# A change to a kernel

A Trainium2 kernel in raw Bass. Each change is traced through the code before it is run; then its result is given, and at the end why.

## The inputs

From the reference program:

~~~python
kernel_name = 'mk_conv_attn_hybrid_d4_conv_nhwc128_r2_65a61b'
~~~

The reference program's inputs, by name, type and shape:

~~~text
x: float32 [2, 32, 32, 64]
L0_conv_w_in: float32 [256, 64]
L0_conv_conv_w: float32 [128, 1, 3, 3]
L0_conv_conv_b: float32 [128]
L0_conv_x_proj_w: float32 [4, 40, 128]
L0_conv_dt_w: float32 [4, 128, 8]
L0_conv_dt_b: float32 [4, 128]
L0_conv_A_logs: float32 [512, 16]
L0_conv_Ds: float32 [512]
L0_conv_ln_w: float32 [128]
L0_conv_ln_b: float32 [128]
L0_conv_w_out: float32 [64, 128]
L1_conv_Wf: float32 [64, 64]
L1_conv_bf: float32 [64]
L1_conv_Wi: float32 [64, 64]
L1_conv_bi: float32 [64]
L1_conv_Wd: float32 [64, 64]
L1_conv_bd: float32 [64]
L1_conv_A_real: float32 [32, 7, 7]
L1_conv_A_imag: float32 [32, 7, 7]
L1_conv_B_real: float32 [32, 7, 7]
L1_conv_B_imag: float32 [32, 7, 7]
L2_attn_w_in: float32 [384, 64]
L2_attn_w_out: float32 [64, 128]
L2_attn_b_out: float32 [64]
L2_attn_ln_w: float32 [64]
L2_ffn_router_w: float32 [64, 8]
L2_ffn_router_b: float32 [8]
L2_ffn_expert_w: float32 [8, 64, 64]
L2_ffn_expert_b: float32 [8, 64]
L3_attn_v_matrix: float32 [4, 8, 1, 64, 64]
L3_attn_q_matrix: float32 [4, 8, 1, 64, 64]
L3_ffn_sigma: float32 [16]
L3_ffn_phi: float32 [2048, 16]
L3_ffn_M_u: float32 [4, 3, 64, 64]
L3_ffn_M_phi_plus: float32 [4, 16, 64, 64]
L3_ffn_M_phi_minus: float32 [4, 16, 64, 64]
L3_ffn_log_weights: float32 [4]
L3_ffn_gumbel: float32 [4]
~~~

## The kernel

This version passes the check below. Parts that the changes do not touch are left out, as marked.

~~~python
from contextlib import ExitStack
import numpy as np
import concourse.bass as bass
from concourse import mybir
F32 = mybir.dt.float32
F32R = mybir.dt.float32r
ALU = mybir.AluOpType
ACT = mybir.ActivationFunctionType
AX = mybir.AxisListType
ADD, SUB, MUL, MAX, MIN = ALU.add, ALU.subtract, ALU.mult, ALU.max, ALU.min
P = 128
B, H, W, C = 2, 32, 32, 64
L = H * W
HALF = L // 2
DI, NS, RANK = 128, 16, 8
DIRS = (1, 2, 3, 0)
ND = len(DIRS)
BLOCKS = ND * B
UNITS = BLOCKS * NS
PAIRS = UNITS // 2
C2 = C // 2
KK = 49
HEADS, DH = 4, 32
TILES = 8
UN = TILES * B
E = 8
LAYERS, LH = 4, 8
KF = 16
TAPS = 3
TOE = 2 * HALF + 1
SPANS = ((0, 64), (64, 128), (128, 256), (256, 512))
LOG_RATE_MAX, STEP_MIN = 69.0, 1e-28
_o = 0
CONST = {}
# ... lines 35 to 38 left out
NCONST = _o
NFIRST = CONST["low"][1]
V_CONVB, V_D, V_LNW, V_LNB, V_BF, V_BI, V_BD, V_BOUT, NVEC = 0, 1, 5, 6, 7, 9, 11, 13, 14
R_LNW, R_RB, R_LW, R_GU, NROW = 0, 64, 72, 76, 80
STEPS = {
# ... lines 44 to 51 left out
def wait(engine, sem, value):
    if isinstance(value, int) and value <= 0:
        return
    engine.wait_ge(sem, value)
def program(nc, x_cm, consts, vec, rows, w_in, conv_w, w_dt, w_bc, par, w_out, w_gate, ab, dft,
            w_qv, w_k, w_attn, w_router, w_expert, b_expert, v_t, q_t, phi, sigma, m_phi, m_u, out):
    with ExitStack() as ctx:
        def sb(name, shape, dtype=F32):
            return ctx.enter_context(nc.sbuf_tensor(name, shape, dtype))
        sems = {}
        def sig(name):
            if name not in sems:
                sems[name] = ctx.enter_context(nc.semaphore(name))
            return sems[name]
        steps_made = {engine: 0 for engine in STEPS}
        def step_of(name):
            return next((engine, names.index(name) + 1) for engine, names in STEPS.items() if name in names)
        def reach(name):
            engine, value = step_of(name)
            steps_made[engine] += 1
            assert steps_made[engine] == value, name
            return sig(engine + "_steps")
        def after(name):
            engine, value = step_of(name)
            return sig(engine + "_steps"), value
        ps = ctx.enter_context(nc.psum_tensor("ps", [P, 8, HALF], F32))
        def banks(a, n=2):
            return ps[:, a:a + n, :].rearrange("p a n -> p (a n)")
# ... lines 80 to 86 left out
        def con(name):
            return cst[:, CONST[name][0]:CONST[name][1]]
        ident = con("ident")
        sel = sb("sel", [P, NS, P], F32R)
        PAD, FRONT, STACKED = 34 * 34, 22 * DI, 2 * HALF
# ... lines 92 to 94 left out
        AREA = 36 * L - 640
        DECAYS, STATES, PRODS, COPIES = 3, 4, 3, 3
        LAG = 2
        area = sb("area", [P, AREA])
        cut = [0]
        def take(n):
            a = cut[0]
            cut[0] += n
            assert cut[0] <= AREA, cut
            return area[:, a:a + n]
# ... lines 105 to 127 left out
        def c_raw(n):
            return rows_raw if n else y_first[:, 0:HALF]
# ... lines 130 to 156 left out
        cut[0] = KF * TOE + 4 * L
        v_sb = take(LAYERS * 256).rearrange("p (l n) -> p l n", l=LAYERS)
        q_sb = take(LAYERS * 4 * P).rearrange("p (l h m) -> p l h m", l=LAYERS, h=4)
        gates = take(6 * P)
        g_two = take(2 * P).rearrange("p (b m) -> p b m", b=B)
        scaled = area[:, cut[0] - L:cut[0]].rearrange("p (i m) -> p i m", i=8)
        t_sb = ln_q[:, 0:512]
        g_sb, is_sb, u_sb, wt_sb = (ln_q[:, 512 + P * a:512 + P * (a + 1)] for a in range(4))
        cut[0] = later
        w_work = take(2 * 256).rearrange("p (a n) -> p a n", a=2)
# ... lines 167 to 190 left out
        phi_dram = nc.dram_tensor("phi_scaled", [2 * KF, 640], F32)
        c_dram = nc.dram_tensor("c_rows", [BLOCKS, 2, NS, L], F32)
        def chainer(engine, sem):
            count = [0]
            def link(ins, hold=True):
                count[0] += 1
                ins.then_inc(sem, 1)
                if hold:
                    engine.wait_ge(sem, count[0])
            return link
        def block_of(u):
            n, i = divmod(u, NS)
            b, k = image_and_way(n)
            return n, b, k, i
        def image_and_way(n):
            b, at = divmod(n, ND)
            return b, (at + 3 * (b == 0)) % ND
        def half(ap, h):
            return ap[:, h * HALF:(h + 1) * HALF]
        def c_landed(engine, u):
            engine.wait_ge(sig(f"c_in_{u % COPIES}"), 16 * (u // COPIES + 1))
        def scan_order(t, k):
            if k == 3:
                return t
            if k == 1:
                return t[:, ::-1]
            turned = t.rearrange("p (h w) -> p w h", h=H)
            return turned if k == 0 else turned[:, ::-1, ::-1]
        def part(view, k, h):
            return half(view, h) if k % 2 else view[:, 16 * h:16 * h + 16, :]
        def lines(t, k):
            return t if k % 2 else t.rearrange("p (w h) -> p w h", w=W)
        EXTRA = {1: ("spec", 0), 2: ("spec", 1), 3: ("skip", 0), 5: ("var", 0)}
        JOB_BEFORE = {2: ("gate", 0)}
# ... lines 225 to 231 left out
        AIDED = [NS * _n + _i for _n in range(1, BLOCKS)
                 for _i in ((2, 6, 11) if _n < ND else (6, 11) if _n < BLOCKS - 1 else (6, 12))]
        LATE = [NS * _n + _i for _n in range(BLOCKS)
                for _i in ((2, 6, 8, 9, 10, 12) if _n == 0 else (2, 3, 4, 7, 8, 9, 12, 15) if _n < BLOCKS - 1 else (4, 15))]
        SKIP_AT = (8, UNITS // 2 + NS)
# ... lines 237 to 241 left out
        BANK = {turn: 2 * (at % 3) for at, turn in enumerate(slots)}
        BANK["z", 0], BANK["rows", 0], BANK["gate", 1] = 4, 2, 6
        FREED = {"z": "relu_ready", "b": "scanned", "a": "scanned", "soft": "delta_ready", "rows": "rows_rounded", "gate": "z_ready", "spec": "spec_out",
                 "skip": "skip_copied", "var": "var_logged", "proj": "proj_copied"}
        SERVED = {u - 3: turn for u, turn in JOB_BEFORE.items() if u > 2}
        OUT_AT, VAR_AT = BANK["b", UNITS - 3], BANK["b", UNITS - 2]
        def own_drives(u):
            return u - sum(v < u for v in AIDED)
        def drive_pair(u):
            return banks(BANK["b", u])
        def halves(t):
            return t[:, 0:HALF], t[:, HALF:L]
# ... lines 254 to 265 left out
            def pairs(t):
                return t.rearrange("p (r n) -> p r n", r=2)
            f, i, x, v, m, n, lg = (pairs(t) for t in (sp_f, sp_i, sp_x, sp_v, sp_m, sp_n, sp_a))
            def both(t):
                return t.unsqueeze(1).broadcast_to([P, 2, HALF])
            def tt(out, a, b, op, hold=True):
                link(dve.tensor_tensor(out, a, b, op), hold)
            def stt(out, a, scalar, b, op0, op1, hold=True):
                link(dve.scalar_tensor_tensor(out, a, scalar, b, op0, op1), hold)
# ... lines 275 to 330 left out
        def units(t):
            return t.rearrange("p (u c) -> p u c", u=UN)
        def over(t, n):
            return t.unsqueeze(2).broadcast_to([P, t.shape[1], n])
        tok_flat = tok[:].rearrange("p j n -> p (j n)")
        st_sum, st_var, st_rstd, st_dif = (small[:, a:a + UN] for a in (64, 80, 96, 112))
        bn = small[:, 256:352].rearrange("p (u s) -> p u s", u=UN)
        def norm_dve(dve, link, n, src, dst, by_half=None):
            for u in range(UN):
                if by_half and u % (UN // 2) == 0:
                    dve.wait_ge(sig(by_half), 1 + 2 * u // UN)
                ins = dve.bn_stats(bn[:, u, :], units(src)[:, u, :])
            link(ins)
            dve.tensor_tensor(st_sum, bn[:, :, 1], bn[:, :, 4], ADD)
            link(dve.tensor_tensor(st_dif, bn[:, :, 1], bn[:, :, 4], SUB), False)
            link(dve.tensor_tensor(st_var, bn[:, :, 2], bn[:, :, 5], ADD))
            link(dve.tensor_tensor(st_dif, st_dif, st_dif, MUL))
            dve.scalar_tensor_tensor(st_var, st_dif, C / 4, st_var, MUL, ADD).then_inc(sig("norm_var"), 1)
            link(dve.scalar_tensor_tensor(units(ln_c), over(st_sum, C), -0.5, units(src), MUL, ADD))
            dve.wait_ge(sig("norm_rstd"), n)
            for h in range(2):
                own = slice(h * UN // 2, (h + 1) * UN // 2)
                dve.tensor_tensor(units(dst)[:, own, :], units(ln_c)[:, own, :], over(st_rstd[:, own], C),
                                  MUL).then_inc(sig("normed"), 1)
        def norm_act(act, link, n):
            act.wait_ge(sig("norm_var"), n)
            link(act.activation(st_rstd, st_var, ACT.Ln, bias=eps5[:], scale=1.0 / C))
            act.activation(st_rstd, st_rstd, ACT.Exp, scale=-0.5).then_inc(sig("norm_rstd"), 1)
        def filtered(engine, p, g):
            s, t = divmod(g, 2)
            wait(engine, sig("convolved"), 4 * p + g + 1)
            if g == 0:
                wait(engine, sig("mixed"), 2 * p)
            b = 0 if engine is nc.scalar else 1
            dst = filt[64 * s:64 * s + 64, :, b, t * HALF:(t + 1) * HALF].rearrange("p a (y n) -> p y a n", y=2)
            src = ps[64 * b:64 * b + 64, 2 + 2 * (g % 2):4 + 2 * (g % 2), :].rearrange("p y (a n) -> p y a n", a=2)
            if b == 0:
                engine.activation(dst, src, ACT.Copy).then_inc(sig("filtered_0"), 1)
            else:
                engine.tensor_copy(dst, src).then_inc(sig("filtered_1"), 1)
        def filter_loop(engine, split_rows):
            def pair(p, parity, more):
                for g in range(4):
                    filtered(engine, p, g)
                    if more and g < 2:
                        split_rows(2 * p + 2 + g, 1 - parity, g)
            pair(0, 0, True)
            with engine.Fori(0, KF // 4 - 1) as twice:
                pair(2 * twice + 1, 1, True)
                pair(2 * twice + 2, 0, True)
            pair(KF // 2 - 1, 1, False)
        def copy_g(engine, l, copy, src):
            b = 0 if engine is nc.vector else 1
            engine.wait_ge(sig("g_done"), l + 1)
            own = slice(64 * b, 64 * b + 64)
            extra = () if b == 0 else (ACT.Copy,)
            for row in range(2):
                at = slice(64 * row, 64 * row + 64)
                copy(g_two[at, b, at], src[own, own], *extra)
            copy(g_sb[own, own], src[own, own], *extra).then_inc(sig(f"g_ready_{b}"), 1)
        def back(engine):
            engine.wait_ge(sig("mixed"), KF)
            h = 0 if engine is nc.scalar else 1
            dst = y_back[:, h * HALF:(h + 1) * HALF].rearrange("p (g n) -> p g n", n=P)[:, :, ::-1]
            src = ps[:, h, :].rearrange("p (g n) -> p g n", n=P)
            if h == 0:
                engine.activation(dst, src, ACT.Copy).then_inc(sig("back_0"), 1)
            else:
                engine.tensor_copy(dst, src).then_inc(sig("back_1"), 1)
        block = ctx.enter_context(nc.Block())
        @block.sync
        def _(sp):
            def load(name, dst, src):
                sp.dma_start(dst, src).then_inc(sig(name), 16)
            load("x_in", x_res[:], x_cm)
            load("w_in_in", w_in_sb, w_in)
            load("pair_in", cst[:, 0:NFIRST], consts[:, 0:NFIRST])
            load("conv_w_in", convw_b, conv_w.broadcast_to([P, 9 * DI]))
            load("w_dt_in", w_dt_sb, w_dt)
            load("vecs_in", vecs[:], vec)
            load("w_rows_in", w_rows, w_bc)
            load("par_in", par_sb[:], par)
            load("consts_in", cst[:, NFIRST:], consts[:, NFIRST:])
            load("rows_in", rowb[:], rows.broadcast_to([P, NROW]))
            load("filters_in", phi_sb, phi)
            load("filters_in", sig_sb[:, 0:1], sigma)
            load("out_gate_in", w_out_sb[:], w_out)
            load("out_gate_in", w_gate_sb[:], w_gate)
            load("out_gate_in", ab_sb, ab)
            load("out_gate_in", dft_sb[0:2 * KK, :, :], dft)
            sp.wait_ge(*after("phi_scaled"))
            sp.dma_start(phi_dram.ap(), phi_sb).then_inc(sig("phi_out"), 16)
            def c_rows_out(n):
                sp.wait_ge(sig("rows_rounded"), n + 1)
                src = c_raw(n)
                for what in ((0, 1) if n else (1,)):
                    for h in range(2):
                        at = 64 * what + 32 * h
                        sp.dma_start(c_dram.ap()[n, what, :, h * HALF:(h + 1) * HALF],
                                     src[at:at + NS, :]).then_inc(sig("c_rows_out"), 16)
            def b_row_in(v):
                at = AIDED.index(v)
                if at:
                    sp.wait_ge(sig("scanned"), AIDED[at - 1] + 1)
                n, i = divmod(v, NS)
                sp.wait_ge(sig("c_rows_out"), 32 + 64 * n)
                sp.dma_start(aid, c_dram.ap()[n, 0, i:i + 1, :].broadcast_to([P, L])).then_inc(sig("b_in"), 16)
# ... lines 438 to 450 left out
            for i in range(4):
                load("m_in", m_in[i], m_phi[:, i])
            load("linear_weights_in", v_sb, v_t)
            load("linear_weights_in", q_sb, q_t)
            sp.wait_ge(sig("joined"), 3)
# ... lines 456 to 465 left out
            for odd, cols in ((0, HALF), (1, HALF + 1)):
                src = bass.AP(phi_dram, 640 * odd + 1 - odd, [[1, P], [2 * 640, KF], [1, cols]])
                sp.dma_start(toep[:, :, odd * HALF:odd * HALF + cols], src).then_inc(sig("toep_in"), 16)
            for h in range(2):
                sp.wait_ge(sig("out_ready"), h + 1)
# ... lines 471 to 473 left out
        def _(pool):
# ... lines 475 to 491 left out
            def weigh(u):
                pool.wait_ge(sig("scanned"), u + 1)
                c_landed(pool, u)
                wait(pool, sig("summed"), u - PRODS + 1)
                k = block_of(u)[2]
                pool.tensor_tensor(scan_order(prod[:, u % PRODS, :], k), lines(state[:, u % STATES, :], k),
                                   lines(c_sb[:, u % COPIES, :], k), MUL).then_inc(sig("weighed"), 1)
            def soft_sum(n):
                b, k = image_and_way(n)
                pool.wait_ge(sig("delta_ready"), n + 1)
                wait(pool, sig("driven"), own_drives(NS * (n - 1)))
                pool.tensor_tensor(lines(u_in[:, n % 2, :], k), lines(delta[:, n % 2, :], k),
                                   scan_order(xc[:, b, :], k), MUL).then_inc(sig("u_ready"), 1)
            def aid_drive(v):
                n, at = v // NS, AIDED.index(v)
                pool.wait_ge(sig("u_ready"), n + 1)
                pool.wait_ge(sig("b_in"), 16 * (at + 1))
                pool.tensor_tensor(aid, aid, u_in[:, n % 2, :], MUL).then_inc(sig("pool_driven"), 1)
            def split_rows(n):
                pool.wait_ge(sig("rows_masked"), n)
                wait(pool, sig("b_spread"), own_drives(NS * (n - 1)))
                pool.tensor_tensor(b_rows[:, n % 2, :], rows_raw[0:64], rows_mask[0:64], ADD).then_inc(sig("rows_ready"), 1)
            def pair_sum(t, made):
                pool.wait_ge(sig("spec_act"), made)
                pool.tensor_tensor(t[:, 0:HALF], t[:, 0:HALF], t[:, HALF:L], ADD).then_inc(sig("spec_pool"), 1)
            def signed(dst, r):
                pool.tensor_scalar(dst[:, 0, :], spec[:, r, :], -1.0, None, MUL)
                pool.tensor_copy(dst[:, 1, :], spec[:, r, :]).then_inc(sig("signed"), 1)
            for u in range(UNITS - 1):
# ... lines 521 to 533 left out
                elif (n, i) == (3, 12):
                    pool.wait_ge(sig("spec_act"), 3)
                    for r in range(2):
                        ins = pool.tensor_tensor(spec[:, r, :], half(scales, 0), spec[:, r, :], MUL)
                    ins.then_inc(sig("spec_pool"), 1)
                elif (n, i) == (3, 14):
                    pool.wait_ge(sig("skip_copied"), 1)
# ... lines 541 to 577 left out
            def weights(k, a):
                if not isinstance(k, int) or k >= 2:
                    pool.wait_ge(sig("mixed"), k - 1)
                pool.tensor_copy(w_work[:, a:a + 1, :], w_seg[:, bass.ds(k, 1), :]).then_inc(sig("w_work_set"), 1)
# ... lines 582 to 588 left out
        def _(act):
# ... lines 590 to 597 left out
            def x_high(b):
                own = slice(64 * b, 64 * b + 64)
                act.activation(pads[b][own, 1:33, 1:33], x_norm[own].rearrange("p (h w) -> p h w", h=H),
                               ACT.Copy).then_inc(sig("x_high"), 1)
            x_high(0)
# ... lines 603 to 632 left out
            def rows_round(n):
                act.wait_ge(sig("rows_done"), n + 1)
                wait(act, sig("rows_ready"), n)
                if n == 0:
                    act.wait_ge(sig("rows_ready"), 1)
                    act.activation(c_raw(0)[64:128], ps[64:128, BANK["rows", 0], :], ACT.Copy).then_inc(sig("rows_rounded"), 1)
                    return
                wait(act, sig("c_rows_out"), 64 * n - 32)
                src = ps[:, BANK["rows", n], :]
                act.activation(rows_raw, src, ACT.Copy)
                act.activation(high(rows_high[0:64]), src[0:64], ACT.Copy).then_inc(sig("rows_rounded"), 1)
            def rows_masked(n):
                act.wait_ge(sig("rows_rounded"), n + 1)
                act.activation(rows_mask[0:64], rows_high[0:64], ACT.Copy, scale=con("low")[0:64]).then_inc(sig("rows_masked"), 1)
# ... lines 647 to 659 left out
            def conv_out(b):
                for h in range(2 - b):
                    act.wait_ge(sig("conv_done"), 1 + h + 2 * b)
                    own = slice(h * HALF, (h + 1) * HALF) if b == 0 else slice(0, L)
                    act.activation(xc[:, b, own], banks((0, 6)[b])[:, own], ACT.Silu,
                                   bias=vecs[:, V_CONVB:V_CONVB + 1]).then_inc(sig("xc_ready"), 1)
            act.wait_ge(sig("par_neg"), 1)
# ... lines 667 to 679 left out
            def gate_out(b):
                act.wait_ge(sig("gate_done"), b + 1)
                act.activation(z_gate[:, b, :], banks(BANK["gate", b]), ACT.Silu).then_inc(sig("z_ready"), 1)
# ... lines 683 to 709 left out
            def weigh_ident():
                act.wait_ge(*after("picked"))
                for i in range(8):
                    ins = act.activation(scaled[:, i, :], ident, ACT.Copy, scale=small[:, 56 + i:57 + i])
                ins.then_inc(sig("scaled_set"), 1)
            def first_image(step):
                if step == 0:
# ... lines 717 to 789 left out
            for h in range(2):
                act.wait_ge(sig("y_var"), h + 1)
                own = half(rstd, h)[64:128]
                link(act.activation(own, ps[64:128, VAR_AT + h, :], ACT.Ln, bias=eps5[64:128]))
                act.activation(own, own, ACT.Exp, scale=-0.5).then_inc(sig("y_rstd"), 1)
            act.wait_ge(sig("gn_var"), 2)
            link(act.activation(small[:, 4:5], small[:, 3:4], ACT.Ln, bias=eps5[:]))
            act.activation(small[:, 5:6], small[:, 4:5], ACT.Exp, scale=-0.5).then_inc(sig("gn_rstd"), 1)
            def pairs(t):
                return t.rearrange("p (r n) -> p r n", r=2)
            act.preload_act_table_set("sigmoid_and_others")
            for g, (dst, col) in enumerate(((sp_f, None), (sp_i, V_BI))):
                act.wait_ge(sig("gates_done"), 2 + g)
                for r in range(2):
                    bias = small[:, 26 + r:27 + r] if col is None else vecs[:, col + r:col + r + 1]
                    ins = act.activation(pairs(dst)[:, r, :], ps[:, 2 * g + r, :], ACT.Sigmoid, bias=bias)
                ins.then_inc(sig("gates_out"), 1)
            act.preload_act_table_set("natural_log_exp_and_others")
            act.wait_ge(sig("gates_done"), 4)
            for r in range(2):
                bias = vecs[:, V_BD + r:V_BD + r + 1]
                ins = act.activation(pairs(sp_a)[:, r, :], ps[:, 4 + r, :], ACT.Abs, bias=bias)
            ins.then_inc(sig("gates_out"), 1)
            act.wait_ge(sig("trace_set"), 1)
            act.activation(sp_o, sp_d, ACT.Square).then_inc(sig("trace_sq"), 1)
# ... lines 815 to 817 left out
            def span_out(i):
                act.wait_ge(sig("m_summed"), i + 1)
                act.activation(w_seg.rearrange("p k (g e) -> p k g e", g=4)[:, :, 3 - i, :],
                               banks(6).rearrange("p (k e) -> p k e", k=KF), ACT.Copy).then_inc(sig("m_added"), 1)
# ... lines 822 to 834 left out
            def to_tokens(n, dst, first=2):
                for h in range(2):
                    act.wait_ge(sig("turned"), 2 * n - 1 + h)
                    act.activation(dst[:, h * HALF:(h + 1) * HALF], ps[:, first + h, :],
                                   ACT.Copy).then_inc(sig("turned_out"), 1)
            to_tokens(1, tok_flat)
            norm_act(act, link, 1)
            span_out(3)
            to_tokens(2, xn_t, 0)
            act.wait_ge(*after("k_max"))
            act.activation(k_e, ps[:, 4:8, :].rearrange("p a n -> p (a n)"), ACT.Exp, bias=small[:, 129:130],
                           accum_out=small[:, 130:131]).then_inc(reach("k_exp"), 1)
            def value(h):
                act.wait_ge(sig("qv_done"), 2 * h + 4)
                act.activation(v_tok[:, h * L:(h + 1) * L], banks(2), ACT.Copy).then_inc(sig("v_out"), 1)
            def query(h):
                act.wait_ge(sig("q_shifted"), h + 1)
                act.activation(q_e[:, h * L:(h + 1) * L], q_e[:, h * L:(h + 1) * L], ACT.Exp).then_inc(sig("q_exp"), 1)
            query(0)
            value(0)
            act.wait_ge(*after("k_turned"))
            act.activation(k_tok, ps[:, 4:8, :].rearrange("p a n -> p (a n)"), ACT.Copy).then_inc(reach("k_tok_ready"), 1)
            value(1)
            query(1)
            for h in range(2):
                act.wait_ge(sig("q_turned"), h + 1)
                act.activation(q_t_sb[:, h * L:(h + 1) * L], banks(2 * h), ACT.Copy).then_inc(sig("q_t_ready"), 1)
            for h in range(2):
                act.wait_ge(sig("attended"), h + 1)
                act.activation(xn[:, h * HALF:(h + 1) * HALF], ps[:, 6 + h, :], ACT.Identity,
                               bias=vecs[:, V_BOUT:V_BOUT + 1]).then_inc(sig("attended_out"), 1)
            norm_act(act, link, 2)
            norm_act(act, link, 3)
            to_tokens(3, xn_t, 0)
            act.wait_ge(*after("r_shifted"))
            act.activation(gates[:, 0:P], gates[:, 0:P], ACT.Exp).then_inc(reach("r_exp"), 1)
            act.wait_ge(*after("g_turned"))
            act.activation(gates[:, 5 * P:6 * P], ps[:, 3, 0:P], ACT.Copy).then_inc(reach("g_t_ready"), 1)
            norm_act(act, link, 4)
            to_tokens(4, xn_t, 0)
            act.wait_ge(*after("zeroed"))
            copy_g(act, 0, act.activation, ps[:, 2, 0:P])
            for l in range(LAYERS):
                act.wait_ge(sig("t_done"), l + 1)
                act.activation(t_sb, ps[:, 3, :], ACT.Copy).then_inc(sig("t_out"), 1)
                act.wait_ge(sig("wt_done"), l + 1)
                act.activation(wt_sb, ps[:, 6, 0:P], ACT.Copy).then_inc(sig("wt_out"), 1)
                if l == 0:
                    act.wait_ge(sig("ar_in"), 16)
                    for i in range(4):
                        act.activation(ar_in[:, i, :], ar_in[:, i, :], ACT.Copy,
                                       scale=small[:, 56 + i:57 + i]).then_inc(sig("ar_weighted"), 1)
                if l < LAYERS - 1:
                    copy_g(act, l + 1, act.activation, ps[:, 7, 0:P])
            act.wait_ge(*after("w_turned"))
            act.activation(wt_sb, ps[:, 6, 0:P], ACT.Copy).then_inc(reach("w_out_ready"), 1)
            def toep_high(k, parity, a):
                if not isinstance(k, int) or k >= 4:
                    act.wait_ge(sig("convolved"), 2 * (k - a) - 4)
                act.activation(toep_hl[parity][:, a, 0:1, :], toep[:, bass.ds(k, 1), :],
                               ACT.Copy).then_inc(sig("toep_high"), 1)
            act.wait_ge(sig("toep_in"), 32)
            for a in range(2):
                toep_high(a, 0, a)
            norm_act(act, link, 5)
            for h in range(2):
                act.wait_ge(sig("normed"), 9 + h)
                act.activation(half(xn_hl[:, 0, :], h), half(xn, h), ACT.Copy).then_inc(sig("xn_high"), 1)
            act.wait_ge(sig("turned"), 10)
            for t in range(2):
                act.activation(u_t[:, t, 1:HALF + 1].rearrange("p (q n) -> p q n", q=4),
                               banks(0).rearrange("p (q t n) -> p t q n", q=4, t=2)[:, t, :, ::-1],
                               ACT.Copy).then_inc(sig("u_t_ready"), 1)
            filter_loop(act, toep_high)
            back(act)
        @block.vector
        def _(dve):
            link = chainer(dve, sig("dve_step"))
            pair_ps = ps[:, 7, 0:2]
            def group_norm(x, n):
                for h in range(2):
                    link(dve.bn_stats(small[:, 8 + 6 * h:14 + 6 * h], x[:, h * HALF:(h + 1) * HALF]))
                dve.bn_aggr(small[:, 0:2], small[:, 8:20]).then_inc(sig("gn_stats"), 1)
                dve.wait_ge(sig("gn_pair"), n)
                link(dve.tensor_copy(small[:, 20:22], pair_ps))
                link(dve.tensor_tensor(small[:, 2:3], small[:, 0:1], small[:, 20:21], SUB))
                dve.scalar_tensor_tensor(small[:, 3:4], small[:, 2:3], small[:, 2:3], small[:, 21:22],
                                         MUL, ADD).then_inc(sig("gn_var"), 1)
                dve.wait_ge(sig("gn_rstd"), n)
# ... lines 924 to 927 left out
            def x_low(b):
                own, other = slice(64 * b, 64 * b + 64), slice(64 * (1 - b), 64 * (1 - b) + 64)
                dve.wait_ge(sig("x_high"), b + 1)
                dve.tensor_tensor(pads[b][other, 1:33, 1:33], x_norm[own].rearrange("p (h w) -> p h w", h=H),
                                  pads[b][own, 1:33, 1:33].bitcast(F32), SUB).then_inc(sig("x_low"), 1)
            x_low(0)
            dve.wait_ge(sig("front_high"), 1)
# ... lines 935 to 965 left out
            def drive_unit(u):
                n, b, k, i = block_of(u)
                if i == 0:
                    dve.wait_ge(sig("u_ready"), n + 1)
                dve.wait_ge(sig("b_spread"), own_drives(u) + 1)
                dve.tensor_tensor(drive_pair(u), drive_pair(u), u_in[:, n % 2, :], MUL).then_inc(sig("driven"), 1)
            def scan_unit(u):
                dve.wait_ge(sig("decayed"), u + 1)
                wait(dve, sig("weighed"), u - STATES + 1)
                if u in AIDED:
                    dve.wait_ge(sig("pool_driven"), AIDED.index(u) + 1)
                    dve.tensor_tensor_scan(state[:, u % STATES, :], banks(BANK["a", u]), aid, 0.0,
                                           MUL, ADD).then_inc(sig("scanned"), 1)
                else:
                    dve.wait_ge(sig("driven"), own_drives(u) + 1)
                    dve.tensor_tensor_scan(state[:, u % STATES, :], decay[:, u % DECAYS, :], drive_pair(u), 0.0,
                                           MUL, ADD).then_inc(sig("scanned"), 1)
# ... lines 983 to 1019 left out
            for h in range(2):
                dve.wait_ge(sig("y_rstd"), h + 1)
                dve.wait_ge(sig("l0_half"), h + 1)
                own = half(scaled_out, h)[64:128]
                link(dve.tensor_tensor(own, ps[64:128, OUT_AT + h, :], half(rstd, h)[64:128], MUL))
                link(dve.tensor_tensor(half(x_res[:], h)[64:128], half(x_res[:], h)[64:128], own, ADD))
            group_norm(x_res, 2)
            dve.tensor_scalar(xn1, x_res[:], small[:, 20:21], small[:, 5:6], SUB, MUL).then_inc(sig("gn_out"), 1)
# ... lines 1028 to 1033 left out
            for h in range(2):
                dve.wait_ge(sig("x_summed"), 3 + h)
                own = slice(2 * h, 2 * h + 2)
                dve.tensor_tensor(quarters(xn_t)[:, own, ::-1, :], quarters(x_res[:])[:, own], quarters(banks(0))[:, own],
                                  ADD).then_inc(sig("joined"), 1)
            norm_dve(dve, link, 1, tok_flat, xn, "turned_out")
            for h in range(2):
                dve.wait_ge(sig("qv_done"), h + 1)
                for b in range(B):
                    col = 132 + 2 * h + b
                    ins = dve.tensor_reduce(small[:, col:col + 1], ps[:, 4 + 2 * b + h, :], AX.X, MAX)
            link(ins)
            link(dve.tensor_reduce(small[:, 128:129], small[:, 132:136], AX.X, MAX))
            dve.tensor_scalar(small[:, 129:130], small[:, 128:129], -1.0, None, MUL).then_inc(reach("k_max"), 1)
            q_banks = banks(0).rearrange("p (u h d) -> p u h d", u=8, h=HEADS)
            def q_half(h):
                st = small[:, 136 + 32 * h:168 + 32 * h]
                rep = st.rearrange("p (u h) -> p u h", u=8).unsqueeze(3).broadcast_to([P, 8, HEADS, DH])
                return st, rep, q_e[:, h * L:(h + 1) * L].rearrange("p (u h d) -> p u h d", u=8, h=HEADS)
            def q_shift(h):
                st, rep, q = q_half(h)
                dve.wait_ge(sig("qv_done"), 2 * h + 3)
                link(dve.tensor_reduce(st.rearrange("p (u h) -> p u h", u=8), q_banks, AX.X, MAX))
                dve.tensor_tensor(q, q_banks, rep, SUB).then_inc(sig("q_shifted"), 1)
            def q_share(h):
                st, rep, q = q_half(h)
                dve.wait_ge(sig("q_exp"), h + 1)
                link(dve.tensor_reduce(st.rearrange("p (u h) -> p u h", u=8), q, AX.X, ADD))
                link(dve.reciprocal(st, st))
                dve.tensor_tensor(q, q, rep, MUL).then_inc(sig("q_ready"), 1)
# ... lines 1064 to 1074 left out
            def row(col, n=C):
                return rowb[:, col:col + n].unsqueeze(1).broadcast_to([P, UN, n])
# ... lines 1077 to 1090 left out
            dve.wait_ge(*after("r_exp"))
            def first_best(dst, src, best):
                link(dve.tensor_reduce(best, src, AX.X, MAX))
                link(dve.tensor_tensor(dst, src, over(best, E), ALU.is_equal))
                link(dve.tensor_tensor(dst, dst, ranks, MUL))
                link(dve.tensor_reduce(den, dst, AX.X, MAX))
                link(dve.tensor_tensor(dst, dst, over(den, E), ALU.is_equal))
            first_best(g2, lg, top)
            link(dve.scalar_tensor_tensor(lg, g2, -2.0, lg, MUL, ADD))
            first_best(g3, lg, top2)
            link(dve.tensor_tensor(g3, g3, over(top2, E), MUL))
            link(dve.tensor_tensor(g2, g2, g3, ADD))
            link(dve.tensor_scalar(den, top2, 1.0, None, ADD))
            link(dve.reciprocal(den, den))
            dve.tensor_tensor(g2, g2, over(den, E), MUL).then_inc(reach("gates_ready"), 1)
            dve.wait_ge(*after("gates_ready"))
            for u in range(UN):
                dve.wait_ge(sig("expert_done"), u + 1)
                if u >= 4 and u % 2:
                    dve.wait_ge(sig("odd_sum"), (u - 4) // 2 + 1)
                elif u >= 4:
                    dve.wait_ge(sig("even_sum"), (u - 4) // 2 + 1)
                dve.tensor_tensor(prods[u % 4].rearrange("p (e c) -> p e c", e=E),
                                  ps[:, 4 + u % 4, :].rearrange("p (e c) -> p e c", e=E),
                                  g2[:, u, :].unsqueeze(2).broadcast_to([P, E, C]), MUL).then_inc(sig("weighted"), 1)
                if u % 2 == 1:
                    dve.wait_ge(sig("weighted"), u)
                    dve.tensor_reduce(units(xn)[:, u - 1, :], prods[(u - 1) % 4].rearrange("p (e c) -> p c e", e=E),
                                      AX.X, ADD).then_inc(sig("even_sum"), 1)
            dve.wait_ge(sig("even_sum"), UN // 2)
            dve.wait_ge(sig("odd_sum"), UN // 2)
            dve.wait_ge(*after("bias_done"))
            link(dve.tensor_tensor(tok_flat, banks(0), xn, ADD))
            dve.sem_inc(reach("moe_done"), 1)
            norm_dve(dve, link, 4, tok_flat, xn)
            dve.memset(is_sb, 0.0)
            dve.memset(g_sb, 0.0)
            dve.memset(g_two, 0.0).then_inc(reach("zeroed"), 1)
            dve.wait_ge(*after("zeroed"))
            copy_g(dve, 0, dve.tensor_copy, ps[:, 2, 0:P])
            for l in range(LAYERS):
                dve.wait_ge(sig("s_done"), l + 1)
                wait(dve, sig("wt_done"), l)
                for b in range(B):
                    r = slice(64 * b, 64 * b + 64)
                    ins = dve.scalar_tensor_tensor(is_sb[r, r], ps[r, 4, r], 1.0 / (L * LH), con("ident")[r, r],
                                                   MUL, ADD)
                ins.then_inc(sig("is_ready"), 1)
                if l < LAYERS - 1:
                    dve.wait_ge(sig("gs_done"), l + 1)
                    dve.tensor_copy(u_sb, ps[:, 5, 0:P]).then_inc(sig("gs_out"), 1)
                    copy_g(dve, l + 1, dve.tensor_copy, ps[:, 7, 0:P])
            def toep_low(k, parity, a):
                dve.wait_ge(sig("toep_high"), k + 1)
                rows = toep_hl[parity]
                dve.tensor_tensor(rows[:, a, 1:2, :], toep[:, bass.ds(k, 1), :],
                                  rows[:, a, 0:1, :].bitcast(F32), SUB).then_inc(sig("toep_low"), 1)
            for a in range(2):
                toep_low(a, 0, a)
            dve.wait_ge(*after("lin_out"))
            link(dve.tensor_tensor(tok_flat, tok_flat, banks(0), ADD))
            dve.sem_inc(reach("lin_done"), 1)
            norm_dve(dve, link, 5, tok_flat, xn)
            for h in range(2):
                dve.wait_ge(sig("xn_high"), h + 1)
                dve.tensor_tensor(half(xn_hl[:, 1, :], h), half(xn, h), half(xn_hl[:, 0, :], h).bitcast(F32),
                                  SUB).then_inc(sig("xn_low"), 1)
            filter_loop(dve, toep_low)
            back(dve)
            for h in range(2):
                dve.wait_ge(sig("out_turned"), h + 1)
                dve.tensor_tensor(fin[:, h * HALF:(h + 1) * HALF], tok_flat[:, h * HALF:(h + 1) * HALF],
                                  ps[:, 2 + h, :], ADD).then_inc(sig("out_ready"), 1)
        @block.tensor
        def _(pe):
            def pair_mean(n):
                pe.wait_ge(sig("gn_stats"), n)
                pe.matmul(ps[:, 7, 0:2], con("pair"), small[:, 0:2], start=True, stop=True).then_inc(sig("gn_pair"), 1)
            def keep_busy(bank, times, cols=HALF):
                for _ in range(times):
                    pe.matmul(ps[:, bank, 0:cols], ident, cst[:, 0:cols], start=True, stop=True)
# ... lines 1172 to 1179 left out
            def convolution(b, h):
                for t in range(9):
                    dy, dx = divmod(t, 3)
                    for part in range(2):
                        mm = pe.matmul(ps[:, (0, 6)[b] + h, :], front_hl[:, part, t * DI:(t + 1) * DI],
                                       pads[b][:, 16 * h + dy:16 * h + dy + 16, dx:dx + W],
                                       start=(t + part == 0), stop=(t + part == 9))
                if h == 1 or b == 0:
                    mm.then_inc(sig("conv_done"), 1)
            def gate(b):
                if b == 0:
                    pe.wait_ge(sig("relu_ready"), 1)
                else:
                    pe.wait_ge(sig("xc_ready"), 3)
                for h in range(2):
                    for low in range(2):
                        mm = pe.matmul(ps[:, BANK["gate", b] + h, :], front_hl[:, low, 10 * DI:11 * DI],
                                       pads[b][:, 16 * h + 1:16 * h + 17, 1:1 + W], start=(low == 0), stop=(low == 1))
                mm.then_inc(sig("gate_done"), 1)
            def project_z(n):
                b, k = image_and_way(n)
                for h in range(2):
                    pe.wait_ge(sig("xc_ready"), 1 + h if n == 0 else 2 + b)
                    mm = pe.matmul(ps[:, BANK["z", n] + h, :], w_z[:, k, :], half(xc[:, b, :], h), start=True, stop=True)
                mm.then_inc(sig("z_done"), 1)
            def project_rows(n):
                b, k = image_and_way(n)
                for what in range(2):
                    for h in range(2):
                        at = 32 * (2 * what + h)
                        mm = pe.matmul(ps[at:at + 32, BANK["rows", n], :], w_rows[:, k, what, :],
                                       part(scan_order(xc[:, b, :], k), k, h), start=True, stop=True)
                mm.then_inc(sig("rows_done"), 1)
            def slot_free(at):
                kind, i = slots[at - 3]
                pe.wait_ge(sig(FREED[kind]), i + 1)
            def spread_b(u):
                n, b, k, i = block_of(u)
                if i == 0:
                    pe.wait_ge(sig("rows_ready"), n + 1)
                for h in range(2):
                    at = 32 * h
                    mm = pe.matmul(ps[:, BANK["b", u] + h, :], sel[at:at + 32, i, :], b_rows[at:at + 32, n % 2, :],
                                   start=True, stop=True)
                mm.then_inc(sig("b_spread"), 1)
            def soft_terms(n, h):
                pe.wait_ge(sig("log_ready"), n + 1)
                pe.wait_ge(sig("rest_ready"), n + 1)
                for at, term in enumerate((tz, te, tw, ta)):
                    mm = pe.matmul(ps[:, BANK["soft", n] + h, :], ident, half(term, h), start=(at == 0), stop=(at == 3))
                if h == 1:
                    mm.then_inc(sig("soft_done"), 1)
# ... lines 1232 to 1346 left out
            def add_parts(bank):
                for h in range(2):
                    pe.matmul(ps[:, bank + h, :], ident, half(sp_m, h), start=True, stop=False)
                    mm = pe.matmul(ps[:, bank + h, :], ident, half(sp_n, h), start=False, stop=True)
                mm.then_inc(sig("x_summed"), 1)
            def segment(i):
                wait(pe, sig("m_added"), i)
                for h in range(2):
                    for s in range(2):
                        mm = pe.matmul(ps[:, 6 + h, :], scaled[:, 4 * s + i, :], half(m_in[i][:, s], h),
                                       start=(i + s == 0), stop=(i + s == 4), skip_group_check=True)
                mm.then_inc(sig("m_summed"), 1)
            def merged(src, r, last):
                for h in range(2):
                    mm = pe.matmul(ps[:, h, :], merge[:, h, r, :], src[:, r * HALF:(r + 1) * HALF],
                                   start=not (r or last), stop=(r == 1))
                    if r == 1:
                        mm.then_inc(sig("x_summed"), 1)
# ... lines 1365 to 1381 left out
            merged(sp_v, 1, True)
            def turn(src, bank, made=0, what="normed"):
                for j in range(TILES):
                    if j % 4 == 0:
                        wait(pe, sig(what), made and made - 1 + j // 4)
                    mm = pe.transpose(ps[:, bank + j // 4, (j % 4) * P:(j % 4 + 1) * P], src(j), ident)
                    if j % 4 == 3:
                        mm.then_inc(sig("turned"), 1)
            def tile(t):
                return lambda j: t[:, j * P:(j + 1) * P]
# ... lines 1392 to 1402 left out
            def queries_and_values(h):
                for what in range(2):
                    wait(pe, sig(("q_shifted", "v_out")[what]), h)
                    for j in range(4 * h, 4 * h + 4):
                        mm = pe.matmul(ps[:, 2 * what + j % 4 // 2, j % 2 * 256:(j % 2 + 1) * 256], tile(xn_t)(j),
                                       w_qv_sb[:, what * 256:(what + 1) * 256], start=True, stop=True)
                    mm.then_inc(sig("qv_done"), 1)
# ... lines 1410 to 1437 left out
                mm.then_inc(sig("attended"), 1)
            for h in range(2):
                pe.wait_ge(sig("attended_out"), h + 1)
                for j in range(4):
                    mm = pe.transpose(ps[:, 4 + h, j * P:(j + 1) * P], tile(xn)(4 * h + j), ident)
            mm.then_inc(reach("attn_out"), 1)
            keep_busy(0, 14)
            turn(tile(xn), 0, 6)
            for j in range(TILES):
                if j % 4 == 0:
                    pe.wait_ge(sig("turned_out"), 5 + j // 4)
                mm = pe.matmul(ps[:, 2, j * 16:(j + 1) * 16], tile(xn_t)(j), w_rt_sb, start=True, stop=True)
            mm.then_inc(reach("router_done"), 1)
            for u in range(UN):
                if u == 4:
                    pe.wait_ge(*after("gates_ready"))
                    pe.transpose(ps[:, 3, 0:P], gates[:, P:2 * P], ident).then_inc(reach("g_turned"), 1)
                if u >= 4:
                    pe.wait_ge(sig("weighted"), u - 3)
                pe.matmul(ps[:, 4 + u % 4, :], tile(xn_t)(u // B), w_exp_sb[:, (u % B) * 512:(u % B + 1) * 512],
                          start=True, stop=True).then_inc(sig("expert_done"), 1)
            pe.wait_ge(*after("g_t_ready"))
            for h in range(2):
                pe.matmul(ps[:, h, :], gates[:, 5 * P:6 * P], half(b_exp_sb, h), start=True, stop=False)
                mm = pe.matmul(ps[:, h, :], ident, half(tok_flat, h), start=False, stop=True)
            mm.then_inc(reach("bias_done"), 1)
            keep_busy(3, 8)
            for j in range(TILES):
                if j % 4 == 0:
                    pe.wait_ge(sig("normed"), 7 + j // 4)
                mm = pe.matmul(ps[:, 2, 0:P], tile(xn)(j), tile(xn)(j), start=(j == 0), stop=(j == TILES - 1))
            mm.then_inc(sig("g_done"), 1)
            turn(tile(xn), 0)
            pe.wait_ge(sig("linear_weights_in"), 32)
            for l in range(LAYERS):
                for b in range(B):
                    pe.wait_ge(sig(f"g_ready_{b}"), l + 1)
                    mm = pe.matmul(ps[:, 3, b * 256:(b + 1) * 256], g_two[:, b, :], v_sb[:, l, :],
                                   start=True, stop=True)
                mm.then_inc(sig("t_done"), 1)
                keep_busy(0, 1, 256)
                pe.wait_ge(sig("t_out"), l + 1)
                t_pairs = t_sb.rearrange("p (b h e) -> p b h e", b=B, h=4)
                for h in range(4):
                    mm = pe.matmul(ps[:, 4, 0:P].rearrange("p (b e) -> p b e", b=B), q_sb[:, l, h, :],
                                   t_pairs[:, :, h, :], start=(h == 0), stop=(h == 3))
                mm.then_inc(sig("s_done"), 1)
                keep_busy(0, 1, 256)
                pe.wait_ge(sig("is_ready"), l + 1)
                if l < LAYERS - 1:
                    pe.matmul(ps[:, 5, 0:P], g_sb, is_sb, start=True, stop=True).then_inc(sig("gs_done"), 1)
                wait(pe, sig("wt_out"), l)
                pe.matmul(ps[:, 6, 0:P], is_sb, wt_sb if l else ident, start=True, stop=True).then_inc(sig("wt_done"), 1)
                if l < LAYERS - 1:
                    pe.wait_ge(sig("gs_out"), l + 1)
                    pe.matmul(ps[:, 7, 0:P], is_sb, u_sb, start=True, stop=True).then_inc(sig("g_done"), 1)
                    keep_busy(0, 1, 256)
            pe.wait_ge(sig("wt_out"), LAYERS)
            pe.transpose(ps[:, 6, 0:P], wt_sb, ident).then_inc(reach("w_turned"), 1)
            pe.wait_ge(*after("w_out_ready"))
            pe.wait_ge(sig("turned_out"), 8)
            for j in range(TILES):
                mm = pe.matmul(ps[:, j // 4, (j % 4) * P:(j % 4 + 1) * P], tile(xn_t)(j), wt_sb, start=True, stop=True)
            mm.then_inc(reach("lin_out"), 1)
            keep_busy(6, 7)
            turn(tile(xn), 0, 10)
            pe.wait_ge(sig("xn_low"), 2)
            def convolve(p, parity, g):
                s, t = divmod(g, 2)
                if g == 0:
                    pe.wait_ge(sig("toep_low"), 2 * p + 2)
                for b in range(B):
                    wait(pe, sig(f"filtered_{b}"), 4 * p + g - 1)
                first = 0 if s == 0 else HALF + t
                for q in range(4):
                    j = 2 * q + (t ^ s)
                    for i, (x_part, row_part) in enumerate(((0, 0), (0, 1), (1, 0))):
                        for y in range(q // 2, 2):
                            at = max(q, 2 * y)
# ... lines 1517 to 1538 left out
            def pair(p, parity):
                for g in range(4):
                    convolve(p, parity, g)
                    if g == 0:
                        for a in range(2):
                            mix(2 * p - 2 + a, a, isinstance(p, int) and p == 1 and a == 0)
# ... lines 1545 to 1557 left out
            for g in (3, 2, 1, 0):
                lo, hi = SPANS[g]
                bank, at = lo // 256, lo % 256
                out_v = ps[:, bank, :].rearrange("p (t n) -> p t n", t=2)[:, :, at:at + hi - lo]
                for a, dst, src in ((0, out_v, u_t[:, :, 1 + lo:1 + hi]), (2, out_v, u_t[:, :, lo:hi]),
                                    (1, out_v[:, 0, :], u_t[:, 1, lo:hi]), (1, out_v[:, 1, :], u_t[:, 0, 1 + lo:1 + hi])):
                    pe.matmul(dst, w_ar[:, g, a, :], src, start=False, stop=False,
                              skip_group_check=True)
            mix(KF - 2, 0)
# ... lines 1567 to 1578 left out
    def part(name):
        return c[:, CONST[name][0]:CONST[name][1]]
# ... lines 1581 to 1597 left out
    at = (12 + k[:, None] // 7) * (t[None, :] // W) + (12 + k[:, None] % 7) * (t[None, :] % W)
# ... lines 1599 to 1601 left out
def layouts(i):
    two = lambda a: np.concatenate([a, a], 0)
    d = list(DIRS)
    def blocks(a):
        out = np.zeros((B, C) + a.shape[1:-1] + (B, a.shape[-1]), np.float32)
        for b in range(B):
            out[b, ..., b, :] = a
        return out.reshape((P,) + a.shape[1:-1] + (B * a.shape[-1],))
    def heads(a):
        return a.reshape(LAYERS, 4, 2, C, C).transpose(2, 4, 0, 1, 3).reshape(P, LAYERS, 4, C)
# ... lines 1612 to 1618 left out
    for col, name in ((V_BF, "bf"), (V_BI, "bi"), (V_BD, "bd")):
        vec[:, col:col + 2] = np.tile(i["L1_conv_" + name].reshape(2, C2).T, (4, 1))
    vec[:, V_BOUT] = np.tile(i["L2_attn_b_out"], 2)
# ... lines 1622 to 1661 left out
_OUT = ((P, TILES * P), "float32")
def kernel(**inputs):
    import concourse.bacc as _bacc
    from concourse.bass_utils import run_bass_kernel_spmd as _run
    arrays = {f"in_{k}_dram": np.ascontiguousarray(v) for k, v in
              layouts({k: np.asarray(v) for k, v in inputs.items()}).items()}
    nc = _bacc.Bacc("TRN2", target_bir_lowering=False, num_devices=1)
    args = [nc.dram_tensor(k, a.shape, mybir.dt.from_np(a.dtype), kind="ExternalInput").ap()
            for k, a in arrays.items()]
    out = nc.dram_tensor("out_0_dram", _OUT[0], F32, kind="ExternalOutput").ap()
    program(nc, *args, out)
    got = _run(nc, [arrays], core_ids=[0]).results[0]["out_0_dram"]
    return got[::-1].reshape(P, 4, 2, B, C).transpose(3, 1, 0, 2, 4).reshape(B, H, W, C)
~~~

## The check

Each version is built for the chip and then run in the instruction-level simulator with its race detector on. The run must end, and the outputs must be finite and agree with the reference within bounds. A version can fail by a data race, a semaphore race, a deadlock, NaN or inf, wrong values, a read of memory that it has not written, or a refusal by the build. The simulator fills memory that was never written with NaN and refuses most reads of bytes that still belong to an earlier tile. The race detector takes semaphore waits and drains, with what follows from them, as order. Queue order serves between TensorE's matmuls and transposes, except in the row-tile case below; on another engine it does not order a compute instruction's write after an earlier compute instruction's read, whatever the distance. It also counts as data races, when nothing orders them, two engines on one PSUM bank and 32-partition quadrant, reads included; two matmuls from different row tiles of one tiling mode into one bank and quadrant; and two Pool instructions in which different Q7 cores both read or both write the same 16 partitions, the cores being counted from each operand's start partition. A wait on an engine's compute instruction covers its earlier compute instructions. Most reads of SBUF or PSUM bytes last written under another tensor's name are refused, padding included.

## Change 1, to the kernel above

~~~diff
--- before.py
+++ after.py
@@ -386,8 +386,9 @@
             extra = () if b == 0 else (ACT.Copy,)
             for row in range(2):
                 at = slice(64 * row, 64 * row + 64)
-                copy(g_two[at, b, at], src[own, own], *extra)
-            copy(g_sb[own, own], src[own, own], *extra).then_inc(sig(f"g_ready_{b}"), 1)
+                ins = copy(g_two[at, b, at], src[own, own], *extra)
+            ins.then_inc(sig(f"g_ready_{b}"), 1)
+            copy(g_sb[own, own], src[own, own], *extra)
         def back(engine):
             engine.wait_ge(sig("mixed"), KF)
             h = 0 if engine is nc.scalar else 1
@@ -876,7 +877,7 @@
             copy_g(act, 0, act.activation, ps[:, 2, 0:P])
             for l in range(LAYERS):
                 act.wait_ge(sig("t_done"), l + 1)
-                act.activation(t_sb, ps[:, 3, :], ACT.Copy).then_inc(sig("t_out"), 1)
+                act.activation(t_sb[:, 256:512], ps[:, 3, 256:512], ACT.Copy).then_inc(sig("t_out"), 1)
                 act.wait_ge(sig("wt_done"), l + 1)
                 act.activation(wt_sb, ps[:, 6, 0:P], ACT.Copy).then_inc(sig("wt_out"), 1)
                 if l == 0:
@@ -1129,6 +1130,8 @@
             dve.wait_ge(*after("zeroed"))
             copy_g(dve, 0, dve.tensor_copy, ps[:, 2, 0:P])
             for l in range(LAYERS):
+                dve.wait_ge(sig("t_done"), l + 1)
+                dve.tensor_copy(t_sb[:, 0:256], ps[:, 3, 0:256]).then_inc(sig("t_out"), 1)
                 dve.wait_ge(sig("s_done"), l + 1)
                 wait(dve, sig("wt_done"), l)
                 for b in range(B):
@@ -1476,7 +1479,7 @@
                                    start=True, stop=True)
                 mm.then_inc(sig("t_done"), 1)
                 keep_busy(0, 1, 256)
-                pe.wait_ge(sig("t_out"), l + 1)
+                pe.wait_ge(sig("t_out"), 2 * l + 2)
                 t_pairs = t_sb.rearrange("p (b h e) -> p b h e", b=B, h=4)
                 for h in range(4):
                     mm = pe.matmul(ps[:, 4, 0:P].rearrange("p (b e) -> p b e", b=B), q_sb[:, l, h, :],
~~~

### Trace

1. Hunks in order.
 - `copy_g`: the `g_ready_{b}` increment moves from the `g_sb` copy to the last `g_two` copy. The `g_sb` copy goes last and carries no increment. Banks 2 (l=0) and 7 are read.
 - ACT layer loop: the `t_sb` copy shrinks to columns 256:512 of bank 3; it still increments `t_out` by 1.
 - DVE layer loop: new wait on `t_done` at l+1, then a copy of `ps[:, 3, 0:256]` to `t_sb[:, 0:256]`, incrementing `t_out` by 1.
 - PE: the wait on `t_out` goes from l+1 to 2l+2.

2. Does `g_ready_b` still cover what its waiter reads? PE waits `pe.wait_ge(sig(f"g_ready_{b}"), l + 1)` and then reads only `g_two[:, b, :]`. `ins` is the row=1 copy; the row=0 copy is earlier on the same engine and a wait on a compute instruction covers that engine's earlier compute instructions. Each call increments once: values 1 to 8 over l=0..7. This closes for `g_two`.

3. Who now orders the `g_sb` copies before `pe.matmul(ps[:, 5, 0:P], g_sb, is_sb, ...)`? On DVE, `copy_g(dve, l, ...)` precedes `is_ready` number l+1, and PE has `pe.wait_ge(sig("is_ready"), l + 1)` directly before. On ACT, `copy_g(act, l, ...)` precedes the ACT `t_out` increment of layer l, and PE passes `pe.wait_ge(sig("t_out"), 2 * l + 2)` before `s_done` and before this matmul. At l=0 that needs 2, one from each engine; at l=3 it needs 8; at l=6 it needs 14. Both halves of `g_sb` are covered.

4. Can a later `g_sb` copy overwrite the operand too soon? The copy for layer l+1 waits `engine.wait_ge(sig("g_done"), l + 2)`. That increment sits on the bank 7 matmul, issued on PE after the `gs_done` matmul, which read `g_sb`, so the write follows the read. The zero blocks come from `dve.memset(g_sb, 0.0)`, which ACT follows through `after("zeroed")`. Closed.

5. Can `t_out` be met by the wrong increments? Layer l+1's increments need `t_done` at l+2, which PE issues only after passing 2l+2. At l=0 the two available increments are ACT's and DVE's first; at l=7 the wait is 16 and exactly 16 have been made. No engine can make two increments in one layer. No semaphore race.

6. Could the new DVE wait close a cycle? `t_done` l+1 needs `g_ready_0` and `g_ready_1` at l+1, both issued before the wait on their engines. DVE then signals `t_out`; PE continues to `s_done`; DVE resumes at `s_done` l+1. At l=7 no further `copy_g` is required. No cycle.

7. Is `t_sb` complete and safely rewritten? DVE fills 0:256 and ACT 256:512, disjoint, all 128 partitions, through the same `t_sb` view. The next write waits `t_done` l+2, after PE's four readers of layer l. Both engines may read PSUM as fp32. Closed.

8. Can the two reads of bank 3 overlap? ACT: `act.wait_ge(sig("t_done"), l + 1)`, then a read of `ps[:, 3, 256:512]`. DVE: the same wait, then a read of `ps[:, 3, 0:256]`. For l=0, the prior work on each is its own `copy_g`, after `g_done` 1; neither waits on the other. Both are released by the single `t_done` increment. The columns are disjoint, but each half is 1 KiB of the same 2 KiB bank, and both reads cover partitions 0 to 127, thus all four quadrants.

9. Does column separation help? The Trainium skill's page "PSUM — Partial Sum Buffer" says ScalarE and VectorE on one bank and quadrant collide, reads against reads included, even at disjoint columns. The check counts the same. By contrast, `copy_g` splits by `own`, partitions 0:64 against 64:128, so its bank reads fall in different quadrants. The new split has no such separation, and no ACT-to-DVE wait lies between the reads. It recurs for every l from 0 to 7.

10. The semaphore counts, `g_sb` ordering and `t_sb` contents all hold. The remaining fault is the unordered pair of bank 3 reads, met first at l=0 and present on every schedule as an unordered pair. The forecast is a data race, of the PSUM bank kind, between ACT and DVE.

Verdict before the run: it fails with a data race (chance of passing: 3 in 100).

### Result

The version failed with a data race.

~~~text
PsumBankConflict: PSUM bank conflict (core 0): Activation READ(ps) and the earlier DVE READ(ps) both use PSUM bank 3, partitions 0-31, and nothing orders them: the earlier instruction is DVE instruction #502 and engine Activation is only synchronized with DVE instructions through #500.
Prior Instruction I-3189 : DVE TensorCopy wait:S[t_done]>=1 out=[dt.float32@area_set+29712:[[36224, 128], [1, 256]]] in=[dt.float32@ps_set+1536:[[4096, 128], [1, 256]]]  update:S[t_out]++1
Current Instruction I-1802 : ACT Activation wait:S[t_done]>=1 out=[dt.float32@area_set+29968:[[36224, 128], [1, 256]]] in=[dt.float32@ps_set+1792:[[4096, 128], [1, 256]], 0, 1, 0] func=ActivationFunctionType.Copy  update:S[t_out]++1
~~~

## Trying a fix

Steps 8 and 9 found this: DVE I-3189 reads bank 3 at offset 1536, Activation I-1802 at 1792, both released by `t_done` >= 1, and nothing orders them on partitions 0-31. Giving ACT's half its own bank keeps both the column split and the overlap.

~~~diff
--- before.py
+++ after.py
@@ -878,5 +878,5 @@
             for l in range(LAYERS):
                 act.wait_ge(sig("t_done"), l + 1)
-                act.activation(t_sb[:, 256:512], ps[:, 3, 256:512], ACT.Copy).then_inc(sig("t_out"), 1)
+                act.activation(t_sb[:, 256:512], ps[:, 1, 256:512], ACT.Copy).then_inc(sig("t_out"), 1)
                 act.wait_ge(sig("wt_done"), l + 1)
                 act.activation(wt_sb, ps[:, 6, 0:P], ACT.Copy).then_inc(sig("wt_out"), 1)
@@ -1476,5 +1476,5 @@
                 for b in range(B):
                     pe.wait_ge(sig(f"g_ready_{b}"), l + 1)
-                    mm = pe.matmul(ps[:, 3, b * 256:(b + 1) * 256], g_two[:, b, :], v_sb[:, l, :],
+                    mm = pe.matmul(ps[:, 3 - 2 * b, b * 256:(b + 1) * 256], g_two[:, b, :], v_sb[:, l, :],
                                    start=True, stop=True)
                 mm.then_inc(sig("t_done"), 1)
~~~

DVE now reads bank 3 and ACT bank 1. PE writes bank 1 only after `g_ready_1`, which follows ACT's `to_tokens(4, xn_t, 0)`, and rewrites it only after `t_out` reaches 2l+2. `keep_busy` stays in bank 0, and `lin_out` takes bank 1 after the loop. Counts and `t_sb` contents are unchanged. The remaining risk is a fault the first one hid, perhaps around the moved `g_sb` copy; its later waits appear to cover it. Chance of passing: 91 in 100.

The patched version passed the check.

The run confirms that the two reads no longer share a bank, and that no second fault lay behind them in the check; the patched version was not run on a chip. The patch cures the fault: it adds no wait, and both copies may still overlap. It keeps every part of the change and gives up only the use of one bank for both halves, taking bank 1 as well during the layer loop.

## Why change 1 failed

Two engines that access one PSUM bank and 32-partition quadrant with nothing to order them conflict, reads included, whatever the columns. The rule is printed with the check and in the Trainium skill's page on PSUM. Before the change one ACT copy read all of bank 3, so bank 3 had no second reader in the layer loop.

A chip would likely be harmed (not run): the page measured overlapping ScalarE and VectorE reads of one bank and quadrant raising `PSUM_COLLISION` and mostly returning wrong data.

The trace in hindsight. The forecast before the run was right, and steps 8 and 9 decided it. The layer count is false in steps 2, 3, 5, 6 and 9: they take l up to 6 or 7, but `LAYERS, LH = 4, 8` and `range(LAYERS)` run l from 0 to 3. The `t_out` waits are therefore 2, 4, 6 and 8, with two increments a layer. Each `g_ready_{b}` ends at 4, not 8; the last `t_out` wait is 8, with exactly 8 increments made, not 16; no `copy_g` follows at l=3; and the unordered reads recur for l=0 to 3. Step 3's values for l=3 and l=6 do not apply to the `g_sb` matmul, which is issued only for l=0 to 2. The arguments hold with the right counts. The message names l=0 only; the recurrence up to l=3 follows from the code, not from the run. The patched version keeps the moved `g_ready_{b}` increment and the 2l+2 wait, so the conclusions of steps 2 to 6, apart from their layer counts, agree with its pass. No step rested on left-out lines.

To carry over. When a PSUM evacuation is divided between ScalarE and VectorE, check that the parts lie in different banks or different 32-partition quadrants, or that a wait orders the two accesses; disjoint columns of one bank are not enough, even for reads.
